# A change to a kernel

A Trainium2 kernel in Tile for eight cores. Each change is traced through the code before it is run; then its result is given, and at the end why.

## The inputs

From the reference program:

~~~python
kernel_name = 'mk_flamingo_gated_d1_seqx_r4_b375f2'
~~~

The reference program's inputs, by name, type and shape, before any split over the cores:

~~~text
x: bfloat16 [4, 512, 512]
ctx_1024: bfloat16 [4, 512, 256]
g_xattn: bfloat16 [1]
g_ffn: bfloat16 [1]
L0_xattn_in_proj_w: bfloat16 [512, 256]
L0_xattn_conv_w: bfloat16 [512, 4]
L0_xattn_conv_b: bfloat16 [512]
L0_xattn_x_proj_w: bfloat16 [48, 512]
L0_xattn_dt_proj_w: bfloat16 [512, 16]
L0_xattn_dt_proj_b: bfloat16 [512]
L0_xattn_A_log: bfloat16 [512, 16]
L0_xattn_D: bfloat16 [512]
L0_ffn_W1: bfloat16 [7, 512, 512]
L0_ffn_Wg: bfloat16 [7, 512, 512]
L0_ffn_W2: bfloat16 [7, 512, 512]
L0_ffn_Ws1: bfloat16 [512, 512]
L0_ffn_Wsg: bfloat16 [512, 512]
L0_ffn_Ws2: bfloat16 [512, 512]
L0_ffn_gate_w: bfloat16 [512, 7]
L0_ffn_gate_b: bfloat16 [7]
L0_ffn_biases: bfloat16 [7]
~~~

## The kernel

This version passes the check below. Parts that the changes do not touch are left out, as marked.

~~~python
import concourse.bass as bass
from concourse import mybir
from concourse.masks import make_identity
from concourse.kernels.custom_comms.mesh import tile_mesh_alltoall_device, tile_mesh_allgather_device
BF = mybir.dt.bfloat16
F32 = mybir.dt.float32
U32 = mybir.dt.uint32
I32 = mybir.dt.int32
ACT = mybir.ActivationFunctionType
ALU = mybir.AluOpType
AX = mybir.AxisListType
GROUPS = [list(range(8))]
B, L, DX, DM, NS, DR = 4, 512, 512, 256, 16, 16
NE = 7
CHUNKS = [(0, 256), (256, 256)]
# ... lines 16 to 23 left out
def kernel(tc, ins, outs):
    nc = tc.nc
    out = outs[0]
    V, S, G, T = nc.vector, nc.scalar, nc.gpsimd, nc.tensor
    from contextlib import ExitStack
    with ExitStack() as es:
        const = es.enter_context(tc.sbuf_pool(name="const", bufs=1))
        work = es.enter_context(tc.sbuf_pool(name="work", bufs=2))
        dram = es.enter_context(tc.tile_pool(name="dram", bufs=1, space=bass.MemoryType.DRAM))
        psm = es.enter_context(tc.psum_pool(name="psm", bufs=1))
        ssm_sb = tc.sbuf_pool(name="ssm_sb", bufs=1)
        sp = ssm_sb.__enter__()
        S.preload_act_table_set("exp_and_others")
        order = tc.manual_schedule()
        order.__enter__()
        ctx_sb = sp.tile([128, 4, DM], BF, name="ctx_sb")
        w_sb = sp.tile([128, 2, 2, DM], BF, name="w_sb")
        nc.sync.dma_start(out=w_sb[:], in_=ins["L0_xattn_in_proj_w"][:, :].rearrange("(h p t) d -> p h t d", h=2, t=2))
        S.dma_start(out=ctx_sb[:], in_=ins["ctx_1024"][0].rearrange("(t p) d -> p t d", p=128))
        cw_bf = sp.tile([128, 2, 2, 4], BF, name="cw_bf")
        nc.sync.dma_start(out=cw_bf[:], in_=ins["L0_xattn_conv_w"][:, :].rearrange("(h p t) k -> p h t k", h=2, t=2))
        xp_sb = sp.tile([48, 512], BF, name="xp_sb")
        S.dma_start(out=xp_sb[:], in_=ins["L0_xattn_x_proj_w"][:, :])
        cb_row = sp.tile([128, 512], BF, name="cb_row")
        G.memset(cb_row[:], 0.0)
        nc.sync.dma_start(out=cb_row[0:1, :], in_=ins["L0_xattn_conv_b"][:].unsqueeze(0))
        dtw_sb = sp.tile([128, 2, DR], BF, name="dtw_sb")
        S.dma_start(out=dtw_sb[:], in_=ins["L0_xattn_dt_proj_w"][:, :].rearrange("(p t) r -> p t r", t=2))
        dtwT = sp.tile([DR + 1, 128, 2], BF, name="dtwT")
        nc.sync.dma_start(out=dtwT[DR:DR + 1, :, :].rearrange("o p t -> o (p t)"), in_=ins["L0_xattn_dt_proj_b"][:].unsqueeze(0))
        alog = sp.tile([128, 2, NS], BF, name="alog")
        S.dma_start(out=alog[:], in_=ins["L0_xattn_A_log"][:, :].rearrange("(p t) r -> p t r", t=2))
        bias_bc = const.tile([128, 8], BF, name="bias_bc")
        V.memset(bias_bc[:], -1e30)
        ident = const.tile([128, 128], BF, name="ident")
        make_identity(nc, ident[:])
        pidx_i = const.tile([128, 1], I32, name="pidx_i")
        G.iota(pidx_i[:], pattern=[[0, 1]], base=0, channel_multiplier=1)
        pid = nc.sync.partition_id()
        half_v = nc.vector.partition_id() // 4
        G.dma_start(out=bias_bc[:, 0:NE], in_=ins["L0_ffn_biases"][:].unsqueeze(0).broadcast_to([128, NE]))
        g_bf = const.tile([128, 2], BF, name="g_bf")
        G.dma_start(out=g_bf[:, 0:1], in_=ins["g_xattn"][:].unsqueeze(0).broadcast_to([128, 1]))
        G.dma_start(out=g_bf[:, 1:2], in_=ins["g_ffn"][:].unsqueeze(0).broadcast_to([128, 1]))
        D_bf = sp.tile([128, 2], BF, name="D_bf")
        G.dma_start(out=D_bf[:], in_=ins["L0_xattn_D"][:].rearrange("(p t) -> p t", t=2))
        gb_col = const.tile([NE, 1], BF, name="gb_col")
        G.dma_start(out=gb_col[:], in_=ins["L0_ffn_gate_b"][:].unsqueeze(1))
        gw_sb = sp.tile([128, 4, NE], BF, name="gw_sb")
        G.dma_start(out=gw_sb[:], in_=ins["L0_ffn_gate_w"][:, :].rearrange("(k p) e -> p k e", p=128))
        xflat = ins["x"][:, :, :].rearrange("b l d -> (b l) d")
        z_sb = sp.tile([128, 2, 512], BF, name="z_sb")
        nc.sync.dma_start(out=z_sb[:], in_=xflat[bass.ds((pid % 4) * 512 + (pid // 4) * 256, 256), :].rearrange("(p t) d -> p t d", t=2))
        xt_sb = []
        for c, (l0, Lc) in enumerate(CHUNKS):
            n = Lc // 8
            xt = const.tile([4 * n, 512], BF, name=f"xt{c}")
            for b in range(4):
                nc.sync.dma_start(out=xt[b * n:(b + 1) * n, :], in_=ins["x"][b, bass.ds(l0 + pid * n, n), :])
            xt_sb.append(xt)
        w1s, wgs, w2s = [None] * 8, [None] * 8, [None] * 8
        def load_slot(s, srcs, pool=None, **kw):
            for lst, nm, src in zip((w1s, wgs, w2s), ("w1", "wg", "w2"), srcs):
                t = (pool or const).tile([128, 4, 512], BF, name=f"{nm}_{s}")
                nc.sync.dma_start(out=t[:], in_=src, **kw)
                lst[s] = t
        def load_routed(s, pool=None, **kw):
            e = nc.sync.value_load(bidx[0:1, s:s + 1], min_val=0, max_val=NE - 1)
            load_slot(s, [ins[k][bass.ds(e, 1), :, :].rearrange("o (k p) h -> p (o k) h", p=128) for k in ("L0_ffn_W1", "L0_ffn_Wg", "L0_ffn_W2")], pool, **kw)
        def load_all_weights():
            load_slot(7, [ins[k][:, :].rearrange("(k p) h -> p k h", p=128) for k in ("L0_ffn_Ws1", "L0_ffn_Wsg", "L0_ffn_Ws2")])
            for s in range(3):
                load_routed(s)
        ssm_ps = tc.psum_pool(name="ssm_ps", bufs=1)
        sps = ssm_ps.__enter__()
        def misc(shape, name, dt=F32, bufs=2):
            return psm.tile(shape, dt, name=name, tag="misc", bufs=bufs)
        mhalf = const.tile([128, 1], F32, name="mhalf")
        V.memset(mhalf[:], -0.5)
        halves = sp.tile([128, 256], BF, name="halves")
        G.memset(halves[:], 0.5)
        xpad = sp.tile([128, 4, 3 + 512], BF, name="xpad")
        V.memset(xpad[:, :, 0:3], 0.0)
        pidx = const.tile([128, 1], F32, name="pidx")
        V.tensor_copy(pidx[:], pidx_i[:])
        I4 = sp.tile([128, 128, 4], BF, name="I4")
        V.tensor_copy(I4[:], ident[:].unsqueeze(2).broadcast_to([128, 128, 4]))
        I16 = sp.tile([128, 128, NS], BF, name="I16")
        G.tensor_copy(I16[:], ident[:].unsqueeze(2).broadcast_to([128, 128, NS]))
        dtlo = []
        for c, (l0, Lc) in enumerate(CHUNKS):
            dl = sp.tile([DR + 1, Lc], BF, name=f"dtlo{c}")
            G.memset(dl[:], 1.0)
            dtlo.append(dl)
        warm = sp.tile([128, 128], BF, name="warm")
        V.memset(warm[:], 0.0)
        wps = misc([128, 128], "wps")
        for i in range(20):
            T.matmul(wps[:], warm[:], warm[:], start=True, stop=True)
        V.tensor_scalar(cw_bf[:], cw_bf[:], 0.5, None, op0=ALU.mult)
        diagcw = sp.tile([128, 4, 128, 4], BF, name="diagcw")
        def mk_diag(e):
            V.tensor_tensor(diagcw[:, e], I4[:], cw_bf[:, e // 2, e % 2, :].unsqueeze(1).broadcast_to([128, 128, 4]), op=ALU.mult)
        mk_diag(0)
        WT = sp.tile([128, 2, 4, 128], BF, name="WT")
        ctxT = sp.tile([128, 2, 512], BF, name="ctxT")
        for dk in range(2):
            pt = sps.tile([128, 4, 128], BF, name="ptw", tag="dbu", bufs=2)
            for e in range(4):
                T.transpose(pt[:, e, :], w_sb[:, e // 2, e % 2, dk * 128:(dk + 1) * 128], ident[:])
            (S.copy if dk else V.tensor_copy)(WT[:, dk], pt[:])
        for hl_ in range(2):
            pt = misc([128, 2, 2, 128], "pt", BF)
            for q in range(2):
                lt = hl_ * 2 + q
                for dk in range(2):
# ... lines 140 to 154 stand in the diff
                e = ep * 2 + q
# ... lines 156 to 198 stand in the diff
            for i in range(2):
                cb_t = sp.tile([128, NS // 2, Lc], BF, name=f"cbc{c}_{i}")
# ... lines 201 to 217 stand in the diff
        def dt_mm(c):
# ... lines 219 to 294 stand in the diff
            G.tensor_copy(Dv[:], D_bf[:])
            for t in range(2):
# ... lines 297 to 312 stand in the diff
            for kt in range(4):
                T.transpose(gq[:, kt, :], gw_sb[:, kt, :], ident[:])
            gT = sp.tile([NE, 4, 128], BF, name="gT")
            S.copy(gT[:], gq[:])
            gp = misc([128, 4, NE], "gp")
            for kt in range(4):
# ... lines 319 to 373 stand in the diff
            n = Lc // 8
            tk = 4 * n
            xp_ = misc([tk, 512], "x1p")
            T.matmul(xp_[:], ident[0:tk, 0:tk], xt_sb[c][:], start=True, stop=False, skip_group_check=True)
            rv = work.tile([128, 2, 2, 4, n], BF, name="rv")
            for h in range(2):
                V.tensor_copy(rv[:, h], recv[:, h * 4:(h + 1) * 4].rearrange("p b t l -> p t b l"))
            for kt in range(4):
                T.matmul(xp_[:, bass.ds((kt // 2) * 256 + kt % 2, 128, step=2)], rv[:, kt // 2, kt % 2].rearrange("p b l -> p (b l)"), ident[:], start=False, stop=(kt == 3), skip_group_check=True)
            st = work.tile([tk, 6], F32, name="st2")
            V.bn_stats(st[:], xp_[:])
            x1 = const.tile([tk, 512], F32, name=f"x1{c}")
            S.copy(x1[:], xp_[:])
            mv = work.tile([tk, 2], F32, name="mv2")
            V.bn_aggr(mv[:], st[:])
            ve = work.tile([tk, 1], F32, name="ve")
            V.tensor_scalar(ve[:], mv[:, 1:2], 1e-5, None, op0=ALU.add)
            r = work.tile([tk, 1], F32, name="r")
            G.tensor_tensor(r[:], ve[:], mhalf[0:tk, 0:1], op=ALU.pow)
            xr = work.tile([tk, 512], BF, name="xr")
            V.tensor_scalar(xr[:], xp_[:], mv[:, 0:1], r[:], op0=ALU.subtract, op1=ALU.mult)
            xnp = misc([128, 4, tk], "xnp", BF)
            for kt in range(4):
                T.transpose(xnp[:, kt, :], xr[:, kt * 128:(kt + 1) * 128], ident[0:tk, 0:tk])
            xn = const.tile([128, 4, tk], BF, name=f"xnT{c}")
            S.copy(xn[:], xnp[:])
            lg = misc([tk, NE], "lg")
            for kt in range(4):
                T.matmul(lg[:], xn[:, kt, :], gwp[:, kt, :], start=(kt == 0), stop=False)
            T.matmul(lg[:], gb_col[:].broadcast_to([NE, tk]), sel8[0:NE, 0:NE], start=False, stop=True)
            mx = work.tile([tk, 1], F32, name="mx")
            V.tensor_reduce(mx[:], lg[:], axis=AX.X, op=ALU.max, negate=True)
            pe = work.tile([tk, 8], F32, name="pe")
            G.memset(pe[:], 0.0)
            ps_ = work.tile([tk, 1], F32, name="psx")
            S.activation(pe[:, 0:NE], lg[:], ACT.Exp, bias=mx[:], accum_out=ps_[:])
            rp = work.tile([tk, 1], F32, name="rp")
            V.reciprocal(rp[:], ps_[:])
            bi = work.tile([tk, 8], F32, name="bi")
            V.scalar_tensor_tensor(bi[:], pe[:], rp[:], bsort[0:tk, :], op0=ALU.mult, op1=ALU.add)
            b8 = work.tile([tk, 8], F32, name="b8")
            V.max(b8[:], bi[:])
            wm = work.tile([tk, 8], F32, name="wm")
            ws = work.tile([tk, 1], F32, name="ws")
            V.scalar_tensor_tensor(wm[:], bi[:], b8[:, 2:3], pe[:], op0=ALU.is_ge, op1=ALU.mult, accum_out=ws[:])
            V.reciprocal(ws[:], ws[:])
            wf = work.tile([tk, 8], BF, name="wf")
            V.tensor_scalar(wf[:], wm[:], ws[:], tgh[0:tk, 1:2], op0=ALU.mult, op1=ALU.mult)
            V.tensor_copy(wf[:, 7:8], tgh[0:tk, 1:2])
            wb = const.tile([128, 8, tk], BF, name=f"wbc{c}")
            for q in range(2):
                wbp = misc([128, 4, tk], "wbp")
                for j in range(4):
                    s = q * 4 + j
                    T.matmul(wbp[:, j, :], wf[:, s:s + 1].broadcast_to([tk, 128]), ident[0:tk, 0:tk], start=True, stop=True)
                S.copy(wb[:, q * 4:(q + 1) * 4, :], wbp[:])
            x1s[c], xnT[c], wbc[c] = x1, xn, wb
            outp[c] = pool.tile([tk, 512], F32, name=f"outp{c}", tag=f"outp{c}", bufs=1)
        def expert(c, s, first):
            tk = CHUNKS[c][1] // 2
            xw = work.tile([128, 4, tk], BF, name="xw")
            (V if c == 0 else G).tensor_tensor(xw[:], xnT[c][:], wbc[c][:, s, :].unsqueeze(1).broadcast_to([128, 4, tk]), op=ALU.mult)
            hid = work.tile([128, 4, tk], BF, name="hid")
            for hp in range(2):
                hps = misc([128, 2, 2, tk], "hps")
                for q in range(2):
                    ht = hp * 2 + q
                    for i, (w, xx) in enumerate(((w1s, xnT[c]), (wgs, xw))):
                        for kt in range(4):
                            T.matmul(hps[:, i, q, :], w[s][:, kt, ht * 128:(ht + 1) * 128], xx[:, kt, :], start=(kt == 0), stop=(kt == 3))
                th = work.tile([128, 2, tk], BF, name="eth")
                S.activation(th[:], hps[:, 0], ACT.Tanh, scale=0.5)
                sl = work.tile([128, 2, tk], BF, name="esl")
                V.scalar_tensor_tensor(sl[:], th[:], 1.0, hps[:, 0], op0=ALU.add, op1=ALU.mult)
                V.tensor_tensor(hid[:, hp * 2:hp * 2 + 2, :], sl[:], hps[:, 1], op=ALU.mult)
            for ht in range(4):
                T.matmul(outp[c][:], hid[:, ht, :], w2s[s][:, ht, :], start=(first and ht == 0), stop=False, skip_group_check=True)
        def finish(c, tail):
            l0, Lc = CHUNKS[c]
            n = Lc // 8
            tk = 4 * n
            ob = tail.tile([tk, 512], BF, name=f"ob{c}")
            V.tensor_tensor(ob[:], outp[c][:], x1s[c][:], op=ALU.add)
            ev = tail.tile([tk, 8, 512], BF, name=f"every{c}")
            tile_mesh_allgather_device(tc, ev[:], ob[:], "R p f -> S p R f", replica_groups=GROUPS)
# ... lines 459 to 484 stand in the diff
        ssm_sb.__exit__(None, None, None)
        with tc.psum_pool(name="tail_ps", bufs=1) as tps, tc.sbuf_pool(name="tail_sb", bufs=1) as tail:
# ... lines 487 to 493 stand in the diff
            for s in range(3, NE):
                with tc.If(nact > s):
                    for c in range(2):
                        expert(c, s, False)
            for c in range(2):
                finish(c, tail)
~~~

## The check

Each version is built for the chip and then run in the instruction-level simulator with its race detector on. The run must end, and the outputs must be finite and agree with the reference within bounds. A version can fail by a data race, a semaphore race, a deadlock, NaN or inf, wrong values, a read of memory that it has not written, or a refusal by the build. The simulator fills memory that was never written with NaN and refuses most reads of bytes that still belong to an earlier tile. Tile gives a tile its slot at its first write; tiles of one tag take their slots in the order in which the code first writes them, while other ready work may be reordered; a deadlock over slots is found when the kernel is built.

## Change 1, to the kernel above

~~~diff
--- before.py
+++ after.py
@@ -140,15 +140,19 @@
                     T.transpose(pt[:, dk, q, :], ctx_sb[:, lt, dk * 128:(dk + 1) * 128], ident[:])
             (S.copy if hl_ else V.tensor_copy)(ctxT[:, :, hl_ * 256:hl_ * 256 + 256], pt[:].rearrange("p a b c -> p a (b c)"))
         u = [sp.tile([128, 4, Lc], BF, name=f"u{c}") for c, (l0, Lc) in enumerate(CHUNKS)]
-        def in_proj(c):
-            l0, Lc = CHUNKS[c]
-            for ep in range(2):
-                xp2 = sps.tile([128, 2, Lc], F32, name="xip", tag="dbu", bufs=2)
-                for q in range(2):
-                    for dk in range(2):
-                        T.matmul(xp2[:, q, :], WT[:, dk, ep * 2 + q, :], ctxT[:, dk, l0:l0 + Lc], start=(dk == 0), stop=(dk == 1))
-                (S.copy if ep else V.tensor_copy)(xpad[:, ep * 2:ep * 2 + 2, 3 + l0:3 + l0 + Lc], xp2[:])
-        def conv(c, ep):
+        xips = {}
+        def in_proj_mm(c, ep):
+            l0, Lc = CHUNKS[c]
+            xp2 = sps.tile([128, 2, Lc], F32, name="xip", tag="dbu", bufs=2)
+            for q in range(2):
+                for dk in range(2):
+                    T.matmul(xp2[:, q, :], WT[:, dk, ep * 2 + q, :], ctxT[:, dk, l0:l0 + Lc], start=(dk == 0), stop=(dk == 1))
+            xips[c, ep] = xp2
+        def in_proj_ev(c, ep, cp):
+            l0, Lc = CHUNKS[c]
+            cp(xpad[:, ep * 2:ep * 2 + 2, 3 + l0:3 + l0 + Lc], xips[c, ep][:])
+        xcs = {}
+        def conv_mm(c, ep):
             l0, Lc = CHUNKS[c]
             xc = misc([128, 2, Lc], "xc")
             for q in range(2):
@@ -156,43 +160,73 @@
                 for k in range(4):
                     T.matmul(xc[:, q, :], diagcw[:, e, :, k], xpad[:, e, l0 + k:l0 + k + Lc], start=(k == 0), stop=False)
                 T.matmul(xc[:, q, :], cb_row[:, bass.ds((e // 2) * 256 + e % 2, 128, step=2)], halves[:, 0:Lc], start=False, stop=True)
-            th = work.tile([128, 2, Lc], BF, name="th")
+            xcs[c, ep] = xc
+        def conv_th(c, ep):
+            xc = xcs[c, ep]
+            th = work.tile([128, 2, CHUNKS[c][1]], BF, name="th")
             S.activation(th[:], xc[:], ACT.Tanh)
+            xcs[c, ep] = xc, th
+        def conv_u(c, ep):
+            xc, th = xcs[c, ep]
             V.scalar_tensor_tensor(u[c][:, ep * 2:ep * 2 + 2, :], th[:], 1.0, xc[:], op0=ALU.add, op1=ALU.mult)
-        in_proj(0)
+        for ep in range(2):
+            in_proj_mm(0, ep)
+            in_proj_ev(0, ep, S.copy if ep else V.tensor_copy)
         xpT = sp.tile([128, 4, 48], BF, name="xpT")
         xq = sps.tile([128, 4, 48], BF, name="xq", tag="y", bufs=1)
         for e in range(4):
             T.transpose(xq[:, e, :], xp_sb[:, bass.ds((e // 2) * 256 + e % 2, 128, step=2)], ident[0:48, 0:48])
         mk_diag(1)
-        conv(0, 0)
+        conv_mm(0, 0)
+        An = sp.tile([128, 2, NS], F32, name="An")
+        S.activation(An[:], alog[:], ACT.Exp)
+        tg = const.tile([128, 2], F32, name="tg")
+        S.activation(tg[:], g_bf[:], ACT.Tanh)
+        conv_th(0, 0)
+        mk_diag(2)
+        mk_diag(3)
+        conv_mm(0, 1)
+        conv_th(0, 1)
+        S.preload_act_table_set("natural_log_exp_and_others")
         V.tensor_copy(xpT[:], xq[:])
         dq = sps.tile([DR, 2, 128], BF, name="dq", tag="y", bufs=1)
         for t in range(2):
             T.transpose(dq[:, t, :], dtw_sb[:, t, :], ident[:])
-        mk_diag(2)
-        mk_diag(3)
-        conv(0, 1)
+        for ep in range(2):
+            in_proj_mm(1, ep)
+        sts = []
+        st = work.tile([128, 6], F32, name="st")
+        V.bn_stats(st[:], z_sb[:, 0, :])
+        sts.append(st)
+        conv_u(0, 0)
         V.tensor_copy(dtwT[0:DR, :, :].rearrange("r p t -> r t p"), dq[:])
-        in_proj(1)
-        An = sp.tile([128, 2, NS], F32, name="An")
-        S.activation(An[:], alog[:], ACT.Exp)
-        tg = const.tile([128, 2], F32, name="tg")
-        S.activation(tg[:], g_bf[:], ACT.Tanh)
-        S.preload_act_table_set("natural_log_exp_and_others")
+        conv_u(0, 1)
         bsort = const.tile([128, 8], BF, name="bsort")
         bidx = const.tile([128, 8], U32, name="bidx")
         uo, cbc, BT = [], [], []
         a0 = {}
-        def xproj_dt(c):
+        xds, bts = {}, {}
+        def xproj_mm(c):
             l0, Lc = CHUNKS[c]
             xd = misc([48, Lc], "xd")
             for e in range(4):
                 T.matmul(xd[:], xpT[:, e, :], u[c][:, e, :], start=(e == 0), stop=(e == 3))
-            dl = dtlo[c]
-            V.tensor_copy(dl[0:DR, :], xd[0:DR, :])
+            nq = Lc // 128
+            bt = misc([128, nq, NS], "bt")
+            for q in range(nq):
+                for e in range(4):
+                    T.matmul(bt[:, q, :], u[c][:, e, q * 128:(q + 1) * 128], xpT[:, e, 16:32], start=(e == 0), stop=(e == 3))
+            xds[c], bts[c] = xd, bt
+        def xproj_dtlo(c):
+            V.tensor_copy(dtlo[c][0:DR, :], xds[c][0:DR, :])
+        def xproj_bc(c):
+            l0, Lc = CHUNKS[c]
+            nq = Lc // 128
+            bt_sb = sp.tile([128, nq, NS], BF, name=f"BT{c}")
+            S.copy(bt_sb[:], bts[c][:])
+            BT.append(bt_sb)
             crow = sp.tile([48, Lc], BF, name=f"crow{c}")
-            S.copy(crow[32:48, :], xd[32:48, :])
+            S.copy(crow[32:48, :], xds[c][32:48, :])
             crow_d = dram.tile([NS, Lc], BF, name=f"crow_d{c}")
             nc.sync.dma_start(out=crow_d[:], in_=crow[32:48, :])
             parts = []
@@ -201,17 +235,8 @@
                 nc.sync.dma_start(out=cb_t[:], in_=crow_d[i * 8:(i + 1) * 8, :].unsqueeze(0).broadcast_to([128, NS // 2, Lc]))
                 parts.append(cb_t)
             cbc.append(parts)
-        def xproj_b(c):
-            l0, Lc = CHUNKS[c]
-            nq = Lc // 128
-            bt = misc([128, nq, NS], "bt")
-            for q in range(nq):
-                for e in range(4):
-                    T.matmul(bt[:, q, :], u[c][:, e, q * 128:(q + 1) * 128], xpT[:, e, 16:32], start=(e == 0), stop=(e == 3))
-            bts = sp.tile([128, nq, NS], BF, name=f"BT{c}")
-            S.copy(bts[:], bt[:])
-            BT.append(bts)
-            o = sp.tile([128, 2, Lc], BF, name=f"uo{c}")
+        def own_u(c):
+            o = sp.tile([128, 2, CHUNKS[c][1]], BF, name=f"uo{c}")
             V.tensor_copy(o[:], u[c][:, bass.ds(half_v * 2, 2), :])
             uo.append(o)
         delta, du, duT, dps, xms = [], [], [], [], []
@@ -219,76 +244,87 @@
             l0, Lc = CHUNKS[c]
             dp = misc([128, 2, Lc], "dp")
             dps.append(dp)
+            for t in range(2):
+                T.matmul(dp[:, t, :], dtwT[:, :, t], dtlo[c][:], start=True, stop=True)
+        def dt_clamp(c):
+            l0, Lc = CHUNKS[c]
             xm = sp.tile([128, 2, Lc], F32, name=f"xm{c}")
             xms.append(xm)
             for t in range(2):
-                T.matmul(dp[:, t, :], dtwT[:, :, t], dtlo[c][:], start=True, stop=True)
+                V.tensor_scalar(xm[:, t, :], dps[c][:, t, :], 30.0, None, op0=ALU.min)
+            delta.append(sp.tile([128, 2, Lc], F32, name=f"delta{c}"))
+            du.append(sp.tile([128, 2, Lc], BF, name=f"du{c}"))
+            duT.append(sp.tile([128, Lc // 128, 2, 128], BF, name=f"duT{c}"))
+        def soft_act(c):
             for t in range(2):
-                V.tensor_scalar(xm[:, t, :], dp[:, t, :], 30.0, None, op0=ALU.min)
-        def mk_db(c, q, eng):
-            d = sp.tile([128, 128, NS], BF, name=f"db{c}_{q}")
-            eng.tensor_tensor(d[:], I16[:], BT[c][:, q, :].unsqueeze(1).broadcast_to([128, 128, NS]), op=ALU.mult)
-            db[c][q] = d
-        def soft(c):
-            l0, Lc = CHUNKS[c]
-            nq = Lc // 128
-            dl = sp.tile([128, 2, Lc], F32, name=f"delta{c}")
-            dd = sp.tile([128, 2, Lc], BF, name=f"du{c}")
-            dT = sp.tile([128, nq, 2, 128], BF, name=f"duT{c}")
-            xm = xms[c]
+                S.activation(xms[c][:, t, :], xms[c][:, t, :], ACT.Exp)
             for t in range(2):
-                S.activation(xm[:, t, :], xm[:, t, :], ACT.Exp)
+                S.activation(xms[c][:, t, :], xms[c][:, t, :], ACT.Ln, bias=1.0)
+        def soft_max(c, t):
+            V.tensor_tensor(delta[c][:, t, :], dps[c][:, t, :], xms[c][:, t, :], op=ALU.max)
+        def mk_du(c, t, eng):
+            eng.tensor_tensor(du[c][:, t, :], delta[c][:, t, :], uo[c][:, t, :], op=ALU.mult)
+        tps_ = {}
+        def duT_mm(c, t):
+            nq = CHUNKS[c][1] // 128
+            tp = misc([128, nq, 128], "tp", BF)
+            for q in range(nq):
+                T.transpose(tp[:, q, :], du[c][:, t, q * 128:(q + 1) * 128], ident[:])
+            tps_[c, t] = tp
+        def duT_ev(c, t, cp):
+            cp(duT[c][:, :, t, :], tps_[c, t][:])
+        def mk_a0(c):
             for t in range(2):
-                S.activation(xm[:, t, :], xm[:, t, :], ACT.Ln, bias=1.0)
-                V.tensor_tensor(dl[:, t, :], dps[c][:, t, :], xm[:, t, :], op=ALU.max)
-                (V if c == 0 else G).tensor_tensor(dd[:, t, :], dl[:, t, :], uo[c][:, t, :], op=ALU.mult)
-                tp = misc([128, nq, 128], "tp", BF)
-                for q in range(nq):
-                    T.transpose(tp[:, q, :], dd[:, t, q * 128:(q + 1) * 128], ident[:])
-                (V.tensor_copy if c == 0 else S.copy)(dT[:, :, t, :], tp[:])
-            delta.append(dl)
-            du.append(dd)
-            duT.append(dT)
-            if c:
-                for t in range(2):
-                    a = sp.tile([128, NS], BF, name=f"a0_{c}_{t}")
-                    S.activation(a[:], An[:, t, :], ACT.Exp, scale=dl[:, t, 0:1])
-                    a0[c, t] = a
-        db = [{} for _ in CHUNKS]
-        sts = []
-        for t in range(2):
-            st = work.tile([128, 6], F32, name="st")
-            V.bn_stats(st[:], z_sb[:, t, :])
-            sts.append(st)
+                a = sp.tile([128, NS], BF, name=f"a0_{c}_{t}")
+                S.activation(a[:], An[:, t, :], ACT.Exp, scale=delta[c][:, t, 0:1])
+                a0[c, t] = a
+        db = [[sp.tile([128, 128, NS], BF, name=f"db{c}_{q}") for q in range(Lc // 128)] for c, (l0, Lc) in enumerate(CHUNKS)]
+        def mk_db(c, q, n0, n1, eng):
+            eng.tensor_tensor(db[c][q][:, :, n0:n1], I16[:, :, n0:n1], BT[c][:, q, n0:n1].unsqueeze(1).broadcast_to([128, 128, n1 - n0]), op=ALU.mult)
+        xproj_mm(0)
         V.tensor_scalar(An[:], An[:], -1.0, None, op0=ALU.mult)
         tgh = const.tile([128, 2], F32, name="tgh")
         V.tensor_scalar(tgh[:], tg[:], 0.5, None, op0=ALU.mult)
-        xproj_dt(0)
-        xproj_b(0)
+        xproj_dtlo(0)
         dt_mm(0)
+        xproj_bc(0)
+        own_u(0)
+        dt_clamp(0)
+        in_proj_ev(1, 0, S.copy)
+        for g in range(4):
+            mk_db(0, 1, 4 * g, 4 * g + 4, G)
+        mk_db(0, 0, 0, 4, V)
+        soft_act(0)
+        for t in range(2):
+            soft_max(0, t)
+            mk_du(0, t, V)
+            duT_mm(0, t)
+        for t in range(2):
+            duT_ev(0, t, V.tensor_copy)
         V.max_with_indices(bsort[:], bidx[:], bias_bc[:])
-        mk_db(0, 1, G)
-        mk_db(0, 0, V)
-        soft(0)
+        st = work.tile([128, 6], F32, name="st")
+        V.bn_stats(st[:], z_sb[:, 1, :])
+        sts.append(st)
+        in_proj_ev(1, 1, V.tensor_copy)
         load_all_weights()
-        order.__exit__(None, None, None)
-        tc.no_sync_barrier()
-        act_order = tc.manual_schedule(engines={mybir.EngineType.Activation})
-        act_order.__enter__()
         sz = sp.tile([128, 2, 512], BF, name="sz")
-        def make_sz():
-            for t in range(2):
-                mv = work.tile([128, 2], F32, name="mv")
-                V.bn_aggr(mv[:], sts[t][:])
-                ve = work.tile([128, 1], F32, name="zve")
-                V.tensor_scalar(ve[:], mv[:, 1:2], 1e-5, None, op0=ALU.add)
-                rs = work.tile([128, 1], F32, name="rs")
-                G.tensor_tensor(rs[:], ve[:], mhalf[:], op=ALU.pow)
-                zn = work.tile([128, 512], BF, name="zn")
-                G.tensor_scalar(zn[:], z_sb[:, t, :], mv[:, 0:1], rs[:], op0=ALU.subtract, op1=ALU.mult)
-                zt = work.tile([128, 512], BF, name="zt")
-                S.activation(zt[:], zn[:], ACT.Tanh, scale=0.5)
-                V.scalar_tensor_tensor(sz[:, t, :], zt[:], 1.0, zn[:], op0=ALU.add, op1=ALU.mult)
+        zns, zts = [], []
+        def sz_norm(t):
+            mv = work.tile([128, 2], F32, name="mv")
+            V.bn_aggr(mv[:], sts[t][:])
+            ve = work.tile([128, 1], F32, name="zve")
+            V.tensor_scalar(ve[:], mv[:, 1:2], 1e-5, None, op0=ALU.add)
+            rs = work.tile([128, 1], F32, name="rs")
+            G.tensor_tensor(rs[:], ve[:], mhalf[:], op=ALU.pow)
+            zn = work.tile([128, 512], BF, name="zn")
+            V.tensor_scalar(zn[:], z_sb[:, t, :], mv[:, 0:1], rs[:], op0=ALU.subtract, op1=ALU.mult)
+            zns.append(zn)
+        def sz_th(t):
+            zt = work.tile([128, 512], BF, name="zt")
+            S.activation(zt[:], zns[t][:], ACT.Tanh, scale=0.5)
+            zts.append(zt)
+        def sz_mul(t):
+            V.scalar_tensor_tensor(sz[:, t, :], zts[t][:], 1.0, zns[t][:], op0=ALU.add, op1=ALU.mult)
         diagD = sp.tile([128, 2, 128], BF, name="diagD")
         def make_route_consts():
             Dv = const.tile([128, 2], F32, name="Dv")
@@ -297,16 +333,17 @@
                 G.tensor_scalar(diagD[:, t, :], ident[:], Dv[:, t:t + 1], None, op0=ALU.mult)
         make_route_consts()
         thr = const.tile([128, 1], F32, name="thr")
-        V.tensor_scalar(thr[:], bsort[:, 2:3], -1.001, None, op0=ALU.add)
         cand = const.tile([128, 8], F32, name="cand")
         nact_f = const.tile([128, 1], F32, name="nact_f")
-        V.tensor_scalar(cand[:], bsort[:], thr[:], 0.0, op0=ALU.is_ge, op1=ALU.add, accum_out=nact_f[:])
         nact_i = const.tile([128, 1], I32, name="nact_i")
-        V.tensor_copy(nact_i[:], nact_f[:])
         bidx_f = const.tile([128, 8], F32, name="bidx_f")
-        V.tensor_copy(bidx_f[:], bidx[:])
         sel8 = const.tile([8, 8], BF, name="sel8")
-        V.tensor_scalar(sel8[:], bidx_f[0:8, :], pidx[0:8, :], None, op0=ALU.is_equal)
+        def make_order():
+            V.tensor_scalar(thr[:], bsort[:, 2:3], -1.001, None, op0=ALU.add)
+            V.tensor_scalar(cand[:], bsort[:], thr[:], 0.0, op0=ALU.is_ge, op1=ALU.add, accum_out=nact_f[:])
+            V.tensor_copy(nact_i[:], nact_f[:])
+            V.tensor_copy(bidx_f[:], bidx[:])
+            V.tensor_scalar(sel8[:], bidx_f[0:8, :], pidx[0:8, :], None, op0=ALU.is_equal)
         gwp = const.tile([128, 4, NE], BF, name="gwp")
         def make_gate():
             gq = misc([NE, 4, 128], "gq", BF)
@@ -319,55 +356,68 @@
                 T.matmul(gp[:, kt, :], gT[:, kt, :], sel8[0:NE, 0:NE], start=True, stop=True)
             S.copy(gwp[:], gp[:])
         a0h = {}
-        def ssm(c, hooks={}):
-            l0, Lc = CHUNKS[c]
-            GN = 1024 // Lc
-            nq = Lc // 128
-            per_bank = 512 // Lc
-            last = c == len(CHUNKS) - 1
-            send = const.tile([128, 8, 2, Lc // 8], BF, name=f"send{c}")
-            for t in range(2):
-                if not last:
-                    a0h[c + 1, t] = const.tile([128, NS], BF, name=f"a0h{c}_{t}")
-                pend = []
-                y = sps.tile([128, Lc], F32, name="y", tag="y", bufs=1)
-                T.matmul(y[:], diagD[:, t, :], uo[c][:, t, :], start=True, stop=False)
-                for g in range(NS // GN):
-                    dA = sp.tile([128, GN, Lc], F32, name="dA", bufs=6)
-                    G.memset(dA[:, :, 0:1], 0.0)
-                    for j in range(GN):
-                        S.activation(dA[:, j, 1:Lc], delta[c][:, t, 1:Lc], ACT.Exp, scale=An[:, t, g * GN + j:g * GN + j + 1])
-                    if (t, g) in hooks:
-                        hooks[t, g]()
-                    pb = sps.tile([128, GN, Lc], F32, name="pb", tag="dbu", bufs=2)
-                    for j in range(GN // per_bank):
-                        n0 = g * GN + j * per_bank
-                        js = slice(j * per_bank, (j + 1) * per_bank)
-                        for q in range(nq):
-                            T.matmul(pb[:, js, q * 128:(q + 1) * 128], duT[c][:, q, t, :], db[c][q][:, :, n0:n0 + per_bank].rearrange("p l n -> p n l"),
-                                     start=(q == 0), stop=(q == nq - 1 and not c), skip_group_check=True)
-                        if c:
-                            T.matmul(pb[:, js, 0:1], ident[:], a0h[c, t][:, n0:n0 + per_bank].unsqueeze(2), start=False, stop=True, skip_group_check=True)
-                    h = sp.tile([128, GN, Lc], BF, name="h", bufs=4)
-                    V.tensor_tensor_scan(h[:].rearrange("p a b -> p (a b)"), dA[:].rearrange("p a b -> p (a b)"),
-                                         pb[:].rearrange("p a b -> p (a b)"), 0.0, op0=ALU.mult, op1=ALU.add)
-                    gs = slice(g * GN, (g + 1) * GN)
-                    pend.append((gs, h))
-                    if (c + 1, t) in a0:
-                        for ps, ph in pend:
-                            G.tensor_tensor(a0h[c + 1, t][:, ps], a0[c + 1, t][:, ps], ph[:, :, Lc - 1], op=ALU.mult)
-                        pend = []
-                    hc = sp.tile([128, GN, Lc], BF, name="hc", bufs=3)
-                    G.tensor_tensor(hc[:], h[:], cbc[c][g * GN // 8][:, (g * GN) % 8:(g * GN) % 8 + GN, :], op=ALU.mult)
-                    for j in range(GN):
-                        n = g * GN + j
-                        T.matmul(y[:], ident[:], hc[:, j, :], start=False, stop=(n == NS - 1))
-                V.scalar_tensor_tensor(send[:, :, t, :], y[:].rearrange("p (s l) -> p s l", s=8), tgh[:, 0:1],
-                                       sz[:, t, l0:l0 + Lc].rearrange("p (s l) -> p s l", s=8), op0=ALU.mult, op1=ALU.mult)
-            recv = const.tile([128, 8, 2, Lc // 8], BF, name=f"recv{c}")
-            tile_mesh_alltoall_device(tc, recv[:].rearrange("p a b c -> p a (b c)"), send[:].rearrange("p a b c -> p a (b c)"),
+        GN = 4
+        NG = NS // GN
+        groups = [(c, t, g) for c in range(len(CHUNKS)) for t in range(2) for g in range(NG)]
+        dAs, pbs, hs, hcs, ys, sends, recvs = {}, {}, {}, {}, {}, {}, {}
+        def mk_dA(i):
+            c, t, g = groups[i]
+            Lc = CHUNKS[c][1]
+            dA = sp.tile([128, GN, Lc], F32, name="dA", bufs=6)
+            G.memset(dA[:, :, 0:1], 0.0)
+            for j in range(GN):
+                S.activation(dA[:, j, 1:Lc], delta[c][:, t, 1:Lc], ACT.Exp, scale=An[:, t, g * GN + j:g * GN + j + 1])
+            dAs[i] = dA
+        def mk_dBu(i):
+            c, t, g = groups[i]
+            Lc = CHUNKS[c][1]
+            nq, per_bank = Lc // 128, 512 // Lc
+            pb = sps.tile([128, GN, Lc], F32, name="pb", tag="dbu", bufs=2)
+            for j in range(GN // per_bank):
+                n0 = g * GN + j * per_bank
+                js = slice(j * per_bank, (j + 1) * per_bank)
+                for q in range(nq):
+                    T.matmul(pb[:, js, q * 128:(q + 1) * 128], duT[c][:, q, t, :], db[c][q][:, :, n0:n0 + per_bank].rearrange("p l n -> p n l"),
+                             start=(q == 0), stop=(q == nq - 1 and not c), skip_group_check=True)
+                if c:
+                    T.matmul(pb[:, js, 0:1], ident[:], a0h[c, t][:, n0:n0 + per_bank].unsqueeze(2), start=False, stop=True, skip_group_check=True)
+            pbs[i] = pb
+        def scan(i):
+            c, t, g = groups[i]
+            h = sp.tile([128, GN, CHUNKS[c][1]], BF, name="h", bufs=6)
+            V.tensor_tensor_scan(h[:].rearrange("p a b -> p (a b)"), dAs[i][:].rearrange("p a b -> p (a b)"),
+                                 pbs[i][:].rearrange("p a b -> p (a b)"), 0.0, op0=ALU.mult, op1=ALU.add)
+            hs[i] = h
+        def mk_hc(i):
+            c, t, g = groups[i]
+            gs = slice(g * GN, (g + 1) * GN)
+            hc = sp.tile([128, GN, CHUNKS[c][1]], BF, name="hc", bufs=3)
+            G.tensor_tensor(hc[:], hs[i][:], cbc[c][g * GN // 8][:, (g * GN) % 8:(g * GN) % 8 + GN, :], op=ALU.mult)
+            hcs[i] = hc
+        def carry(i):
+            c, t, g = groups[i]
+            gs = slice(g * GN, (g + 1) * GN)
+            if (c + 1, t) not in a0h:
+                a0h[c + 1, t] = const.tile([128, NS], BF, name=f"a0h{c}_{t}")
+            G.tensor_tensor(a0h[c + 1, t][:, gs], a0[c + 1, t][:, gs], hs[i][:, :, CHUNKS[c][1] - 1], op=ALU.mult)
+        def mk_y(i):
+            c, t, g = groups[i]
+            Lc = CHUNKS[c][1]
+            if g == 0:
+                ys[c, t] = sps.tile([128, Lc], F32, name="y", tag="y", bufs=1)
+                T.matmul(ys[c, t][:], diagD[:, t, :], uo[c][:, t, :], start=True, stop=False)
+            for j in range(GN):
+                T.matmul(ys[c, t][:], ident[:], hcs[i][:, j, :], start=False, stop=(g == NG - 1 and j == GN - 1))
+        def mk_send(c, t):
+            l0, Lc = CHUNKS[c]
+            if t == 0:
+                sends[c] = const.tile([128, 8, 2, Lc // 8], BF, name=f"send{c}")
+            V.scalar_tensor_tensor(sends[c][:, :, t, :], ys[c, t][:].rearrange("p (s l) -> p s l", s=8), tgh[:, 0:1],
+                                   sz[:, t, l0:l0 + Lc].rearrange("p (s l) -> p s l", s=8), op0=ALU.mult, op1=ALU.mult)
+        def a2a(c):
+            recvs[c] = const.tile([128, 8, 2, CHUNKS[c][1] // 8], BF, name=f"recv{c}")
+            tile_mesh_alltoall_device(tc, recvs[c][:].rearrange("p a b c -> p a (b c)"), sends[c][:].rearrange("p a b c -> p a (b c)"),
                                       "R p S f -> S p R f", replica_groups=GROUPS)
-            return recv
         x1s, xnT, wbc, outp = {}, {}, {}, {}
         def route(c, recv, pool):
             l0, Lc = CHUNKS[c]
@@ -459,26 +509,44 @@
             for b in range(4):
                 eng = nc.sync if b % 2 else nc.scalar
                 eng.dma_start(out=out[b, l0:l0 + Lc, :].rearrange("(r j) d -> j r d", r=8), in_=ev[b * n:(b + 1) * n])
-        def first():
-            S.preload_act_table_set("exp_and_others")
-            conv(1, 0)
-            conv(1, 1)
-            make_sz()
-            make_gate()
-        def second():
-            S.preload_act_table_set("natural_log_exp_and_others")
-            xproj_dt(1)
-            xproj_b(1)
-            dt_mm(1)
-            soft(1)
-        def third():
-            mk_db(1, 0, V)
-            mk_db(1, 1, V)
-            S.preload_act_table_set("exp_and_others")
-            act_order.__exit__(None, None, None)
-        r0 = ssm(0, {(0, 1): first, (0, 3): second, (1, 1): third})
-        r1 = ssm(1)
-        route(0, r0, psm)
+        extra = {
+            0: [lambda: conv_mm(1, 0), lambda: S.preload_act_table_set("exp_and_others"), lambda: conv_th(1, 0), lambda: sz_norm(0),
+                lambda: mk_db(0, 0, 4, 8, V), make_order],
+            1: [lambda: conv_u(1, 0), lambda: conv_mm(1, 1), lambda: conv_th(1, 1), lambda: sz_norm(1), lambda: mk_db(0, 0, 8, 16, V)],
+            2: [lambda: conv_u(1, 1), lambda: xproj_mm(1), lambda: sz_th(0), lambda: sz_th(1), lambda: S.preload_act_table_set("natural_log_exp_and_others")],
+            3: [lambda: xproj_dtlo(1), lambda: dt_mm(1), lambda: xproj_bc(1), lambda: own_u(1)],
+            4: [lambda: dt_clamp(1), lambda: soft_act(1)],
+            5: [lambda: soft_max(1, 0), lambda: soft_max(1, 1), lambda: mk_du(1, 0, V), lambda: mk_du(1, 1, V), lambda: duT_mm(1, 0), lambda: duT_mm(1, 1),
+                lambda: duT_ev(1, 0, S.copy), lambda: duT_ev(1, 1, S.copy), lambda: mk_a0(1), lambda: S.preload_act_table_set("exp_and_others"),
+                lambda: [carry(j) for j in range(6)],
+                lambda: sz_mul(0)],
+            6: [lambda: mk_db(1, 0, 0, 8, V), lambda: mk_db(1, 1, 0, 8, V), lambda: sz_mul(1)],
+            7: [lambda: mk_db(1, 0, 8, 16, V), lambda: mk_db(1, 1, 8, 16, V), make_gate],
+        }
+        LA, LB, LY = 2, 1, 2
+        n_g = len(groups)
+        for i in range(-LA, n_g + LY + 1):
+            if 0 <= i + LA < n_g and groups[i + LA][0] < len(delta):
+                mk_dA(i + LA)
+            if 0 <= i + LB < n_g and i + LB >= 0:
+                mk_dBu(i + LB)
+            if 0 <= i < n_g:
+                scan(i)
+                mk_hc(i)
+                if groups[i][0] + 1 < len(CHUNKS) and (groups[i][0] + 1, groups[i][1]) in a0:
+                    carry(i)
+            k = i - LY
+            if 0 <= k < n_g:
+                mk_y(k)
+                c, t, g = groups[k]
+                if g == NG - 1:
+                    mk_send(c, t)
+                    if t == 1:
+                        a2a(c)
+            for f in extra.get(i, ()):
+                f()
+        order.__exit__(None, None, None)
+        route(0, recvs[0], psm)
         for s in (7, 0, 1, 2):
             expert(0, s, s == 7)
         ssm_ps.__exit__(None, None, None)
@@ -487,7 +555,7 @@
             nact_s = nc.sync.value_load(nact_i[0:1, 0:1], min_val=3, max_val=7)
             for s in range(3, NE):
                 load_routed(s, tail, cond=nact_s > s, bounds_check="skip_entire_dma")
-            route(1, r1, tps)
+            route(1, recvs[1], tps)
             for s in (7, 0, 1, 2):
                 expert(1, s, s == 7)
             nact = nc.values_load(nact_i[0:1, 0:1], min_val=3, max_val=7)
~~~

### Trace

1. The diff, hunk by hunk.
 - Hunk 1: `in_proj` splits into `in_proj_mm` / `in_proj_ev` (PSUM tag `dbu`, bufs 2), and `conv` splits into `conv_mm`, `conv_th`, `conv_u` (tag `misc`, bufs 2).
 - Hunk 2: the prologue order changes. `An` and `tg` move up, `in_proj_mm(1, ep)` moves ahead of `conv_u(0, *)`, and `xproj_mm` writes `xd` and `bt` together (`misc`).
 - Hunk 3: `xproj_b` is divided, with `own_u` making `uo`.
 - - [Hunk 4: `dt_mm` and `soft` split into `dt_mm`, `dt_clamp`, `soft_act`, `soft_max`, `mk_du`, `duT_mm`, `duT_ev`, `mk_a0`.] `mk_db` now writes only the slice `n0:n1` of preallocated `db[c][q]`. `make_sz` becomes `sz_norm`, `sz_th`, `sz_mul`.
 - Hunk 5: the ordering constants move into `make_order`.
 - Hunk 6: `ssm` becomes per-group functions over 16 groups: `dA` bufs 6, `h` bufs 6 (was 4), `hc` bufs 3, `pb` in `dbu`, `y` in `y`.
 - Hunk 7: a software-pipelined loop with `LA, LB, LY = 2, 1, 2` and an `extra` table of hooks.
 - Hunk 8: `recvs[1]` replaces `r1`.

2. Prologue `dbu`. The order is two `ptw`, `xip` (0,0), `xip` (0,1), then `xip` (1,0) and (1,1). Chunk 0's pair is evacuated by `in_proj_ev(0, ep, ...)` inside its loop. Chunk 1's pair holds both slots until `in_proj_ev(1, 0, S.copy)` and `in_proj_ev(1, 1, V.tensor_copy)`, both written before the loop's first `pb`. No `pb` competes with them.

3. `misc`, chunk 0. `xc`(0,0) and `xc`(0,1) are last read by `conv_u(0, 0)` and `conv_u(0, 1)`, before `xproj_mm(0)` takes both slots for `xd` and `bt`. Then `dt_mm(0)` wants a slot for `dp` while `xproj_bc(0)`, which reads `bt` and `xd`, is written after it. Is that a cycle? For `dp`'s slot the Tensor engine waits on `S.copy(bt_sb[:], bts[c][:])`; the other slot waits on `S.copy(crow[32:48, :], ...)`. Those depend on the earlier `xproj_mm(0)` matmuls and not on `dp`. If the manual order is kept per engine, no ring forms. The definition of `manual_schedule` is not printed, so a small doubt stays.

4. `misc`, chunk 1: `xc`(1,0) at i=0, `xc`(1,1) at i=1, `xd`/`bt` at i=2 after `conv_u(1, 1)`, `dp` at i=3, `tp` at i=5 after `soft_max`. The pattern matches step 3, with the same one-way wait.

5. Rotations in the loop. `pb(i+1)` is written in trip i before `scan(i)`, so two are live and bufs 2 suffices. `hc(i)` is read by `mk_y(i)` in trip i+2, so three are live and bufs is 3. `h(0)` is kept until `carry(0)` in `extra[5]`. By then `scan(5)` has taken the sixth slot, and `scan(6)` reuses slot 0 after the carry. These counts hold.

6. The hooks run last in a trip: `for f in extra.get(i, ()): f()` follows `mk_dA`, `mk_dBu`, `scan`, `mk_y` and `mk_send`. Does every `db` slice exist before `mk_dBu` reads it? Before the loop, `db[0][1]` is written in full by four G calls, but `db[0][0]` only by `mk_db(0, 0, 0, 4, V)`, that is columns 0:4.
 - i=-2: `mk_dA(0)` only.
 - i=-1: `mk_dA(1)` and `mk_dBu(0)`. With `per_bank` = 512/256 = 2, n0 is 0 then 2, so columns 0:4 are read. Written.
 - i=0: `mk_dA(2)`, then `mk_dBu(1)`. Here g=1 and n0 is 4 then 6, so q=0 reads `db[0][0][:, :, 4:8]`. Its only writer, `mk_db(0, 0, 4, 8, V)`, sits in `extra[0]`, after this read.
 - i=1: `mk_dBu(2)` reads columns 8:12, whose writer `mk_db(0, 0, 8, 16, V)` sits in `extra[1]`, also later.
 
 A write traced after the read can only be ordered behind it, so it cannot supply the read. The matmul at i=0 streams unwritten bf16 from `db[0][0]` into `pb`.

7. Could an earlier writer cover those columns? The old `mk_db` filled all of `d` with `I16 * BT` before `ssm(0)`. The new tile comes from a list comprehension that only calls `sp.tile`, and no memset touches `db`. The gap stands.

8. Chunk 1's `db`: group 8 is fed at i=7 from columns 0:8, written in `extra[6]`. Group 10 is fed at i=9 from columns 8:12, written in `extra[7]`. `a0h[1, 0]` is filled by `carry(0..3)` in `extra[5]` and first read at i=7. `a0h[1, 1]` is filled by `carry(4..7)` by i=7 and first read at i=11. Chunk 1 is in order.

9. `sz`: `mk_send(0, 0)` fires when k=3, hence i=5, inside the trip body. `sz_mul(0)`, the only writer of `sz[:, 0, :]`, is the last hook of `extra[5]`. `mk_send(0, 0)` therefore reads `sz[:, 0, 0:256]` when no instruction has yet written any part of that tile, so it has had no first write to earn a slot. `sz_mul(1)` at i=6 precedes `mk_send(0, 1)` at i=9 and is in time.

10. Remaining checks. `tgh`, `diagD` and `uo[0]` precede their readers. `make_order` at i=0 precedes `make_gate` at i=7 and `route`. `mk_dA(8)` at i=6 finds `len(delta)` equal to 2, from `dt_clamp(1)` at i=4. GpSimd touches no PSUM: `carry`, `mk_hc` and `mk_db` use SBUF operands. Vector's `mk_du` also reads SBUF.

11. Weighing. Two reads stand ahead of their only writers: `db[0][0][:, :, 4:8]` in trip 0 (with 8:12 in trip 1), and `sz[:, 0]` in trip 5. Both are certain on every schedule, since the traced order makes the write wait for the read. Never-written bytes hold NaN, so NaN could be the symptom named. The first event, though, is the read of unwritten memory, and the wholly unwritten `sz` may be caught even at build. The slot question of steps 3 and 4 is only a possibility. The forecast is a failure by reading memory not yet written.

Verdict before the run: it reads memory that it has not written, or goes out of bounds (chance of passing: 3 in 100).

### Result

The version read memory that it had not written, or went out of bounds.

~~~text
concourse.bass_interp.WorkerFailure: Worker process crashed during simulation: 1 (exit code 1), 2 (exit code 1), 3 (exit code 1), 4 (exit code 1), 5 (exit code 1), 6 (exit code 1), 7 (exit code 1), 8 (exit code 1)
Worker 1 raised RuntimeError: Attempt to read data for sbuf tensor db0_0_309 (id: 46) accessed memory that's uninitialized
(The other workers' errors are in this exception's `raised`, and on stderr.)
~~~

## Trying a fix

Step 6 found this fault: db0_0 in the message is `db[0][0]`, whose columns 4:8 and 8:16 are written one trip after their matmuls. Step 9 names the same slip in `sz_mul(0)`. Each write must be traced before its read, so these hooks move one trip earlier.

~~~diff
--- before.py
+++ after.py
@@ -511,14 +511,14 @@
                 eng.dma_start(out=out[b, l0:l0 + Lc, :].rearrange("(r j) d -> j r d", r=8), in_=ev[b * n:(b + 1) * n])
         extra = {
+            -1: [lambda: mk_db(0, 0, 4, 8, V)],
             0: [lambda: conv_mm(1, 0), lambda: S.preload_act_table_set("exp_and_others"), lambda: conv_th(1, 0), lambda: sz_norm(0),
-                lambda: mk_db(0, 0, 4, 8, V), make_order],
-            1: [lambda: conv_u(1, 0), lambda: conv_mm(1, 1), lambda: conv_th(1, 1), lambda: sz_norm(1), lambda: mk_db(0, 0, 8, 16, V)],
+                lambda: mk_db(0, 0, 8, 16, V), make_order],
+            1: [lambda: conv_u(1, 0), lambda: conv_mm(1, 1), lambda: conv_th(1, 1), lambda: sz_norm(1)],
             2: [lambda: conv_u(1, 1), lambda: xproj_mm(1), lambda: sz_th(0), lambda: sz_th(1), lambda: S.preload_act_table_set("natural_log_exp_and_others")],
             3: [lambda: xproj_dtlo(1), lambda: dt_mm(1), lambda: xproj_bc(1), lambda: own_u(1)],
-            4: [lambda: dt_clamp(1), lambda: soft_act(1)],
+            4: [lambda: dt_clamp(1), lambda: soft_act(1), lambda: sz_mul(0)],
             5: [lambda: soft_max(1, 0), lambda: soft_max(1, 1), lambda: mk_du(1, 0, V), lambda: mk_du(1, 1, V), lambda: duT_mm(1, 0), lambda: duT_mm(1, 1),
                 lambda: duT_ev(1, 0, S.copy), lambda: duT_ev(1, 1, S.copy), lambda: mk_a0(1), lambda: S.preload_act_table_set("exp_and_others"),
-                lambda: [carry(j) for j in range(6)],
-                lambda: sz_mul(0)],
+                lambda: [carry(j) for j in range(6)]],
             6: [lambda: mk_db(1, 0, 0, 8, V), lambda: mk_db(1, 1, 0, 8, V), lambda: sz_mul(1)],
             7: [lambda: mk_db(1, 0, 8, 16, V), lambda: mk_db(1, 1, 8, 16, V), make_gate],
~~~

Columns 4:8 are now written in trip -1 and 8:16 in trip 0, ahead of `mk_dBu(1)` and `mk_dBu(2)`. `sz_mul(0)` runs in trip 4, after `sz_th(0)` in trip 2 and before `mk_send(0, 0)` in trip 5. No tile or buffer is added, and the earlier build found no slot deadlock. A later fault that the first one hid, perhaps around the collectives or values, is the remaining risk. Chance of passing: 88 in 100.

The patched version passed the check.

The run confirms that the reads it checks on the executed paths now find written data and that the slots still resolve; the patched version was not run on a chip. The patch cures the fault and gives up only the later places of three hooks. The cause's "one trip after their matmuls" is false: columns 4:8 and 8:12 were written in the same trip, after the matmuls, and 12:16 before theirs. `sz_mul(0)` could also stand in `extra[3]`; its move was not tested alone.

## Why change 1 failed

The rule is Tile's: it orders conflicting accesses in traced order, so a write traced after a read cannot feed it. It holds for `sz[:, 0]` too. The kernel before the change was protected because `mk_db` filled the whole tile before `ssm(0)`, and `make_sz` ran in a hook ahead of the first use of `sz`.

A chip would be harmed (not run): leftover bytes would enter `pb`, then the scan and the output.

The trace in hindsight. The forecast was right. Step 6 decided it, by running trips -1, 0 and 1 and placing the hooks after `mk_dBu`; step 7 excluded any other writer. One detail of step 8 is false: group 8, fed at i=7, reads only columns 0:4, since `GN` = 4, and columns 4:8 are read by group 9 at i=8. Both are written in `extra[6]`, so the step's conclusion stands.

Step 11's doubt whether `sz` "may be caught even at build" is settled: the error was raised in the simulation, so the build accepted this version.

Step 9's second fault follows from the code but was not reached in the failing run. The patched version does not have it: `sz_mul(0)` runs in trip 4, ahead of `mk_send(0, 0)` in trip 5, and `sz_mul(1)` stays in trip 6, in time for trip 9.

Steps 3 and 4 left the slot order partly open; the patched version keeps those lines and passed, so no deadlock was found.

To carry over. When a tile's fill, whole or in slices, is moved into the trips of a software-pipelined loop, compute for each slice the trip that writes it and the trip that first reads it, counting the lookahead and whether the hooks run before or after the trip's own reads.
